# A change to a kernel

A Trainium2 kernel in raw Bass. Each change is traced through the code before it is run; then its result is given, and at the end why.

## The inputs

From the reference program:

~~~python
kernel_name = 'mk_conv_preact_d2_conv_nhwc768_r2_1bedc6'
~~~

The reference program's inputs, by name, type and shape:

~~~text
x: float32 [2, 48, 48, 384]
L0_conv_registers: float32 [16, 384]
L0_conv_qkv_w: float32 [1152, 384]
L0_conv_qkv_b: float32 [1152]
L0_conv_out_w: float32 [384, 384]
L0_conv_out_b: float32 [384]
L1_conv_router_w: float32 [4, 384]
L1_conv_router_b: float32 [4]
L1_conv_fc1_w: float32 [4, 96, 384]
L1_conv_fc1_b: float32 [4, 96]
L1_conv_fc2_w: float32 [4, 384, 96]
L1_conv_fc2_b: float32 [4, 384]
~~~

## The kernel

This version passes the check below. Parts that the changes do not touch are left out, as marked.

~~~python
# ... lines 1 to 7 stand in the diff
N = H * W
P = 128
KC = C // P
HEADS, DH = 4, 32
REGS = 16
WIN = 7
TR, TC = 8, 16
STRIPS, TPS = H // TR, W // TC
TILES = STRIPS * TPS
SN = TPS * P
RR, RC = TR + WIN - 1, TC + WIN - 1
RK = RR * RC
KEYS = RK + REGS
ROWS = (5, 5, 4)
LEN = (5 * RC, 5 * RC, 4 * RC + REGS)
AT = (0, 5 * RC, 10 * RC)
GROUPS, EPS = 32, 1e-5
WS = 16.0
SCORE = DH ** -0.5 / WS ** 2
EXPERTS, HID = 4, 96
LAST0 = H - TR - 3
PADROWS = LAST0 + RR - H
KPAD = PADROWS * W
STAGES = IMAGES * KC
GCH = 768
GN_STEPS = KC * (N // GCH)
def build(nc, x, wqkv, wo, fc1, fc2, rw, regs, qkb, bv, ob, fb1, fb2, rb, masks, gmat, ident, ident16, tri, out):
    ctx = ExitStack()
    with ctx:
        sb = lambda name, shape, dt=F32: ctx.enter_context(nc.sbuf_tensor(name, shape, dt))
        sem = lambda name: ctx.enter_context(nc.semaphore(name))
# ... lines 39 to 52 stand in the diff
        ID = sb("ID", [P, P])
        QT = sb("QT", [P, 2, 2, SN], F16)
        KT = sb("KT", [P, 2, 2, SN], F16)
        VT = sb("VT", [P, 2, TPS, P])
# ... lines 57 to 70 stand in the diff
        gs = cols["gs"].rearrange("p (c s) -> p c s", s=2)
        wraw = QS[:, 0:2 * 3 * KC * C].bitcast(F32)
        oraw = KS[:, 0:2 * KC * C].bitcast(F32)
        rraw = KS[:, 2 * KC * C:2 * KC * C + 2 * KC * REGS].bitcast(F32)
        vreg_sb = KS[:, 4096:4096 + 2 * C].bitcast(F32)
# ... lines 76 to 78 left out
        st6 = O32[:, :, :].rearrange("p t n -> p (t n)")[:, 0:KC * STRIPS * 6].rearrange("p (c s e) -> p c s e", c=KC, e=6)
# ... lines 80 to 83 left out
        f1raw = QS[:, 0:2 * KC * C].bitcast(F32)
        f2raw = QS[:, 2 * KC * C:4 * KC * C].bitcast(F32)
        rwraw = QS[:, 4 * KC * C:4 * KC * C + 2 * KC * EXPERTS].bitcast(F32)
        b2raw = QS[:, 4 * KC * C + 64:4 * KC * C + 64 + 2 * C].bitcast(F32)
        G2 = QS[:, 6 * KC * C:8 * KC * C].bitcast(F32).rearrange("p (k n) -> p k n", k=KC)
# ... lines 89 to 93 left out
        CX = k32[:, 4 * SN:4 * SN + 2 * C].rearrange("p (t n) -> p t n", t=2)
        r32 = k32[:, 6 * SN:]
# ... lines 96 to 107 left out
        CH = c16[:, 0:72].rearrange("p (t e) -> p t e", e=EXPERTS)
        CL = c16[:, 72:144].rearrange("p (t e) -> p t e", e=EXPERTS)
        CS = c16[:, 144:336].rearrange("p (t n) -> p t n", t=2)
        CT = c16[:, 336:336 + 2 * SN].rearrange("p (t n) -> p t n", t=2)
# ... lines 112 to 117 stand in the diff
        xh = lambda img, s, c, n0, n: XH[:, bass.ds(img * (2 * KC * N) + (s * KC + c) * N + n0, n)]
        S_BANK = lambda h: ps[:, h, :]
        T_BANK = lambda i: ps[:, 4 + i, :]
# ... lines 121 to 138 stand in the diff
            eng.wait_ge(sem, count)
        block = ctx.enter_context(nc.Block())
        def strip_walk(eng, st, body):
            t0, p0 = eng.snap(st * TILES), eng.snap(st * (TILES // 2))
            body(0, 0, t0, p0)
            with eng.Fori(0, 2) as m:
                t1, p1 = eng.snap(st * TILES + m * 6), eng.snap(st * (TILES // 2) + m * 3)
                body(1, m, t1, p1)
                body(2, m, t1, p1)
            t2, p2 = eng.snap(st * TILES), eng.snap(st * (TILES // 2))
            body(5, 0, t2, p2)
        def x_strip(img, a):
            base = X[:, :].rearrange("p (i k n) -> p i k n", i=IMAGES, k=KC)
            return base[:, bass.ds(img, 1), :, bass.ds(a * SN, SN)].rearrange("p i k n -> p (i k) n")
        def expert_walk(eng, img, hidden, result):
            def both(i, m, prior):
                n0 = eng.snap(img * STRIPS + m * 2)
# ... lines 156 to 159 left out
            with eng.Fori(0, 2) as m:
# ... lines 161 to 163 left out
            if result:
                result(5, eng.snap(img * STRIPS + 5), 5)
        ct_bank = ps[0:96, 5, 0:SN // 2].bitcast(F16)
        def flat(t, part):
            return t[:, part, :, :].rearrange("p k n -> p (k n)")
        def region_view(ap):
            return bass.AP(ap.tensor, ap.offset, [list(ap.ap[0]), [W, RR], [1, RC]])
        raster = lambda ap: ap.rearrange("p (b r c) -> p r b c", r=TR, b=TPS)
        @block.sync
        def _(sp):
            for img in range(IMAGES):
# ... lines 175 to 181 stand in the diff
                             zeros).then_inc(s["vpad"], 16)
            sp.wait_ge(s["vpad"], 32)
            sp.wait_ge(s["vr_sb"], 1)
# ... lines 185 to 240 stand in the diff
            for j in range(3):
                sp.dma_start(b2raw[DH * j:DH * j + EXPERTS, :], fb2).then_inc(s["b2_in"], 16)
            sp.dma_start(TRI.rearrange("p i j -> p (i j)"), tri).then_inc(s["tri_in"], 16)
            sp.dma_start(ID16, ident16).then_inc(s["id16_in"], 16)
            sp.dma_start(G2, gmat).then_inc(s["c2_in"], 16)
            with sp.Fori(0, IMAGES) as img:
                with sp.Fori(0, STRIPS) as a:
                    n = sp.snap(img * STRIPS + a)
                    sp.wait_ge(s["y_done"], n * KC + KC + CREDIT)
                    sp.dma_start(out[bass.ds(img, 1), :, :, bass.ds(a * SN, SN)].rearrange("i p k n -> (i p) k n"),
                                 x_strip(img, a)).then_inc(s["y_out"], 16)
# ... lines 252 to 258 stand in the diff
                                   (rb.partition_broadcast(P), cols["rb"], "b_in")):
                pool.dma_start(dst, src).then_inc(s[name], 16)
            def low_halves(img, n):
                for i in range(GN_STEPS):
                    c, n0 = divmod(i * GCH, N)
# ... lines 264 to 269 left out
            with pool.Fori(0, STAGES) as st:
                def split(i, m, tile0, pair0):
                    for b in range(TPS):
                        t = 3 * i + b
                        n0 = pool.snap(m * (2 * SN) + t * P)
                        counted(pool, s["norm"], done(tile0 + t))
                        hi, lo = OS[:, bass.ds(n0, P)], OS[:, bass.ds(n0 + N, P)]
                        nc.gpsimd.tensor_copy(hi, O32[:, t % 2, :]).then_inc(s["ohi"], 1)
                        pool.wait_ge(s["ohi"], tile0 + t + 1)
                        nc.gpsimd.tensor_tensor(lo, O32[:, t % 2, :], hi, ALU.subtract).then_inc(s["osplit"], 1)
                strip_walk(pool, st, split)
            pool.wait_ge(s["op_done"], STAGES * STRIPS + CREDIT)
            nc.gpsimd.memset(CS, 0.0).then_inc(s["csz"], 1)
            pool.wait_ge(s["csz"], 1)
            with pool.Fori(0, IMAGES) as img:
                low_halves(img, pool.snap(img + IMAGES))
                counted(pool, s["comb"], img + 1)
                with pool.Fori(0, STRIPS // 2) as m:
                    for i in range(2 * TPS):
                        tile = pool.snap(img * TILES + m * (2 * TPS) + i)
                        e0 = pool.snap(m * (2 * TPS * EXPERTS) + i * EXPERTS)
                        pool.wait_ge(s["cb_mm"], gone(tile))
                        one = lambda ap: ap.rearrange("p t e -> p (t e)")[:, bass.ds(e0, EXPERTS)]
                        nc.gpsimd.tensor_copy(CX[:, i % 2, :].rearrange("p (e h) -> p e h", e=EXPERTS),
                                              one(CB).unsqueeze(2).broadcast_to([P, EXPERTS, HID]))
                        for j, part in enumerate((CH, CL, CH)):
                            last = nc.gpsimd.tensor_copy(CS[:, i % 2, DH * j:DH * j + EXPERTS], one(part))
                        last.then_inc(s["cx_cs"], 1)
                        if i % TPS == TPS - 1:
                            for k in range(KC):
                                unit = pool.snap(img * (STRIPS * KC) + m * (2 * KC) + (i // TPS * KC + k))
                                pool.wait_ge(s["hf"], done(unit))
                                pool.wait_ge(s["hh"], unit + 1)
                                nc.gpsimd.tensor_tensor(HW[:, i // TPS, 1, k, :], HF[:, (i // TPS * 3 + k) % 2, :],
                                                        HW[:, i // TPS, 0, k, :], ALU.subtract).then_inc(s["hl"], 1)
        @block.vector
        def _(dve):
# ... lines 307 to 313 stand in the diff
                    k[0] += 1
                    ins.then_inc(s["chain"], 1)
                    counted(dve, s["chain"], base + k[0])
                return link, k
# ... lines 318 to 322 left out
            V.tensor_scalar(cols["qkb16"], cols["qkb"], WS, None, ALU.mult).then_inc(s["b16"], 1)
# ... lines 324 to 340 left out
            def group_norm(img, n, link):
# ... lines 342 to 349 left out
                V.tensor_tensor(mv[:, :, 1], mv[:, :, 1], cols["sq"], ALU.add).then_inc(s["gn_st"], 1)
                dve.wait_ge(s["gn_mm"], n + 1)
                link(V.tensor_copy(cols["gs"], ps[:, 7, 0:2 * KC]))
                link(V.tensor_tensor(cols["sq"], gs[:, :, 0], gs[:, :, 0], ALU.mult))
                V.scalar_tensor_tensor(out=cols["var"], in0=gs[:, :, 1], scalar=EPS, in1=cols["sq"],
                                       op0=ALU.add, op1=ALU.subtract).then_inc(s["gn_var"], 1)
                dve.wait_ge(s["gn_sd"], n + 1)
                link(V.reciprocal(cols["rstd"], cols["sd"]))
                V.scalar_tensor_tensor(out=cols["nb"], in0=gs[:, :, 0], scalar=-1.0, in1=cols["rstd"],
                                       op0=ALU.mult, op1=ALU.mult).then_inc(s["gn_par"], 1)
                dve.wait_ge(s["gn_par"], n + 1)
                for i in range(GN_STEPS):
                    c, n0 = divmod(i * GCH, N)
                    if not (isinstance(n, int) and n * GN_STEPS + i < 2):
                        dve.wait_ge(s["gn_lo"], n * GN_STEPS + max(i - 1, 0))
                    V.tensor_scalar(gtmp[:, i % 2, :], xs(img, c, n0, GCH), cols["rstd"][:, c:c + 1],
                                    cols["nb"][:, c:c + 1], ALU.mult, ALU.add).then_inc(s["gn_t"], 1)
            GN_LINKS = 6
            for img in range(IMAGES):
                link, k = chain(img * (GN_LINKS + 1))
                dve.wait_ge(s[f"x_in{img}"], 16 * KC)
                group_norm(img, img, link)
                dve.wait_ge(s["gn_hi"], GN_STEPS * (img + 1))
                dve.wait_ge(s["gn_t"], GN_STEPS * (img + 1))
                for c in range(KC):
# ... lines 375 to 391 stand in the diff
                dve.wait_ge(s["rbs"], tile0 + t + 1)
                dve.wait_ge(s["osplit"], gone(tile0 + t))
                V.tensor_tensor(O32[:, p, :], O_BANK(p)[:, 0:P], RB[:, p, :], ALU.mult).then_inc(s["norm"], 1)
            with dve.Fori(0, IMAGES) as img:
                with dve.Fori(0, KC) as g:
                    st = dve.snap(img * KC + g)
                    with dve.Fori(0, STRIPS // 2) as m:
                        for i in (0, 1):
# ... lines 400 to 431 stand in the diff
                                normalise(t - 1, tile0)
                    strip_walk(dve, st, step)
                    normalise(TILES - 1, dve.snap(st * TILES))
                    with dve.Fori(0, STRIPS // 2) as m:
                        for i in (0, 1):
                            n = dve.snap(st * STRIPS + m * 2 + i)
                            dve.wait_ge(s["op_mm"], n + 1)
                            for j in range(KC):
                                xj = xs(img, j, m * (2 * SN) + i * SN, SN)
                                last = V.scalar_tensor_tensor(out=xj, in0=ps[:, 3 * i + j, 0:SN], scalar=1 / WS, in1=xj,
                                                              op0=ALU.mult, op1=ALU.add)
                            last.then_inc(s["op_done"], 1)
            dve.wait_ge(s["op_done"], STAGES * STRIPS + CREDIT)
# ... lines 445 to 454 left out
            with dve.Fori(0, IMAGES) as img:
                link, k = chain(dve.snap(img * LINKS + BASE))
                group_norm(img, dve.snap(img + IMAGES), link)
                dve.wait_ge(s["lg_mm"], img * TILES + TILES)
# ... lines 459 to 464 left out
                pair = [P, TILES, EXPERTS, EXPERTS]
# ... lines 466 to 482 left out
                def weigh(i, n, a):
                    dve.wait_ge(s["cb_mm"], n * TPS + TPS + CREDIT)
                    for k_ in range(KC):
                        u, unit = (3 * i + k_) % 2, n * KC + k_
                        dve.wait_ge(s["ge"], done(unit))
                        dve.wait_ge(s["hl"], gone(unit))
                        V.tensor_tensor(HF[:, u, :], ps[:, 2 + k_, 0:SN], GE[:, u, :], ALU.mult).then_inc(s["hf"], 1)
                def result(i, n, a):
                    for j in range(KC):
                        xj = xs(img, j, a * SN, SN)
                        dve.wait_ge(s["y_mm"], n * KC + j + 1 + Y_CREDIT)
                        V.scalar_tensor_tensor(out=xj, in0=ps[:, 6 + (3 * i + j) % 2, 0:SN], scalar=1 / WS, in1=xj,
                                               op0=ALU.mult, op1=ALU.add).then_inc(s["y_done"], 1)
                expert_walk(dve, img, weigh, result)
        @block.scalar
        def _(act):
# ... lines 499 to 505 left out
            for g in range(KC):
                last = A(KR[:, 0, g, :], ps[:, 0, REGS * g:REGS * (g + 1)], ACT.Identity,
                         bias=cols["qkb16"][:, KC + g:KC + g + 1])
            last.then_inc(s["kr_hi"], 1)
            def group_norm(img, n):
                act.wait_ge(s["gn_var"], n + 1)
                A(cols["sd"], cols["var"], ACT.Sqrt).then_inc(s["gn_sd"], 1)
                act.wait_ge(s["gn_par"], n + 1)
                for i in range(GN_STEPS):
                    c, n0 = divmod(i * GCH, N)
                    A(xh(img, 0, c, n0, GCH), xs(img, c, n0, GCH), ACT.Identity, bias=cols["nb"][:, c:c + 1],
                      scale=cols["rstd"][:, c:c + 1]).then_inc(s["gn_hi"], 1)
# ... lines 518 to 530 stand in the diff
                act.wait_ge(s["pv"], done(tile0 + t))
                nc.scalar.copy(RB[:, t % 2, :], O_BANK(t % 2)[:, P:2 * P]).then_inc(s["rbs"], 1)
            with act.Fori(0, IMAGES) as img:
                with act.Fori(0, KC) as g:
                    st = act.snap(img * KC + g)
                    with act.Fori(0, STRIPS // 2) as m:
                        for i in (0, 1):
# ... lines 538 to 548 stand in the diff
                        for b in range(TPS):
                            t = 3 * i + b
                            exps(t, tile0, (0, 1))
                            keys_out(t, tile0, 0)
# ... lines 553 to 556 left out
                    strip_walk(act, st, step)
                    rb_out(TILES - 1, act.snap(st * TILES))
# ... lines 559 to 564 left out
            for j in range(3):
                last = A(B2[DH * j:DH * j + EXPERTS, :], b2raw[DH * j:DH * j + EXPERTS, :], ACT.Copy, scale=WS)
            last.then_inc(s["b2s"], 1)
            with act.Fori(0, IMAGES) as img:
                group_norm(img, act.snap(img + IMAGES))
                act.wait_ge(s["ex_in"], img + 1)
                A(EX, EX, ACT.Exp).then_inc(s["ex_out"], 1)
                def hidden(i, n, a):
                    for k_ in range(KC):
                        u, unit = (3 * i + k_) % 2, n * KC + k_
                        act.wait_ge(s["h_mm"], unit + 1)
# ... lines 576 to 582 stand in the diff
                        u, unit = (3 * i + k_) % 2, n * KC + k_
                        act.wait_ge(s["hf"], done(unit))
                        nc.scalar.copy(HW[:, i % 2, 0, k_, :], HF[:, u, :]).then_inc(s["hh"], 1)
                expert_walk(act, img, hidden, None)
        @block.tensor
        def _(pe):
            mm = nc.tensor.matmul
            def split_product(bank, lhsT, rhs, steps=KC, finish=True):
                for k in range(steps):
                    for n, (a, b) in enumerate(((0, 0), (0, 1), (1, 0))):
                        last = mm(bank, lhsT(a, k), rhs(b, k), start=(k == 0 and n == 0),
# ... lines 594 to 597 left out
            for g in range(KC):
                last = split_product(ps[:, 0, REGS * g:REGS * (g + 1)], lambda a, k: WQ[:, a, k, C + g * P:C + (g + 1) * P],
                                     lambda b, k: RG[:, b, k, :])
            last.then_inc(s["kr_mm"], 1)
            split_product(ps[0:REGS, 1, 0:C], lambda a, k: RG[:, a, k, :], lambda b, k: WQ[:, b, k, 2 * C:3 * C]
                          ).then_inc(s["vr_mm"], 1)
            def group_means(n, G):
                pe.wait_ge(s["gn_st"], n + 1)
                for j in range(KC):
                    for k in range(KC):
                        last = mm(ps[:, 7, 2 * j:2 * j + 2], G[:, k, j * P:(j + 1) * P], mv[:, k, :], start=(k == 0), stop=(k == KC - 1))
                last.then_inc(s["gn_mm"], 1)
            pe.wait_ge(s["c_in"], 16)
            for img in range(IMAGES):
                group_means(img, G)
            pe.wait_ge(s["kr_lo"], 1)
# ... lines 614 to 642 stand in the diff
                    for h in range(HEADS):
                        mm(O_BANK(p)[DH * h:DH * (h + 1), 0:P], VR[0:LEN[c], p, c, DH * h:DH * (h + 1)],
                           PT[0:LEN[c], p, h, c * P:(c + 1) * P], start=(c == 0), stop=(c == 2))
                nc.tensor.transpose(O_BANK(p)[:, P:2 * P], RX[:, p, :], ID[:, :]).then_inc(s["pv"], 1)
            with pe.Fori(0, IMAGES) as img:
                with pe.Fori(0, KC) as g:
                    st = pe.snap(img * KC + g)
                    counted(pe, s["gn_lo"], img * GN_STEPS + GN_STEPS)
                    counted(pe, s["op_done"], st * STRIPS + CREDIT)
                    with pe.Fori(0, STRIPS // 2) as m:
                        for i in (0, 1):
                            n = pe.snap(st * STRIPS + m * 2 + i)
                            x_ = lambda b, k: xh(img, b, k, m * (2 * SN) + i * SN, SN)
                            pe.wait_ge(s["q_lo"], gone(n))
                            split_product(ps[:, 3 * i, 0:SN], lambda a, k: WQ[:, a, k, bass.ds(g * P, P)], x_).then_inc(s["q_mm"], 1)
                            pe.wait_ge(s["k_lo"], gone(n))
                            split_product(ps[:, 3 * i + 1, 0:SN], lambda a, k: WQ[:, a, k, bass.ds(g * P + C, P)],
                                          lambda b, k: raster(x_(b, k))).then_inc(s["k_mm"], 1)
                            pe.wait_ge(s["v_sb"], gone(n))
                            for b_ in range(TPS):
                                last = split_product(ps[:, 3 * i + 2, P * b_:P * (b_ + 1)],
                                                     lambda a, k: xh(img, a, k, m * (2 * SN) + (i * SN + b_ * P), P),
                                                     lambda b, k: WQ[:, b, k, bass.ds(g * P + 2 * C, P)])
                            last.then_inc(s["v_mm"], 1)
# ... lines 667 to 681 stand in the diff
                            nxt = None
                            if t < TILES - 1:
                                a1 = i + (b + 1) // TPS
                                if a1 == 0 or a1 == 5:
                                    row0 = 0 if a1 == 0 else LAST0
# ... lines 687 to 696 stand in the diff
                    values(TILES - 1, pe.snap(st * TILES), pe.snap(st * (TILES // 2)))
                    counted(pe, s["osplit"], st * TILES + TILES + CREDIT)
                    with pe.Fori(0, STRIPS // 2) as m:
                        for i in (0, 1):
                            n = pe.snap(st * STRIPS + m * 2 + i)
                            pe.wait_ge(s["op_done"], gone(n))
                            for j in range(KC):
                                last = split_product(ps[:, 3 * i + j, 0:SN],
                                                     lambda a, k: WO[:, a, :, :].rearrange("p k n -> p (k n)")[:, bass.ds(g * C + j * P, P)],
                                                     lambda b, k: OS[:, bass.ds(m * (2 * SN) + (i * SN + b * N), SN)], steps=1)
                            last.then_inc(s["op_mm"], 1)
            pe.wait_ge(s["c2_in"], 16)
            pe.wait_ge(s["op_done"], STAGES * STRIPS + CREDIT)
            pe.wait_ge(s["flo"], 4)
            pe.wait_ge(s["id16_in"], 16)
            with pe.Fori(0, IMAGES) as img:
                pe.wait_ge(s["y_done"], img * (STRIPS * KC) + CREDIT)
                group_means(pe.snap(img + IMAGES), G2)
                counted(pe, s["gn_lo"], img * GN_STEPS + (IMAGES + 1) * GN_STEPS)
                with pe.Fori(0, TILES) as t:
                    last = split_product(ps[:, 7, bass.ds(t * EXPERTS, EXPERTS)], lambda a, k: xh(img, a, k, t * P, P),
                                         lambda b, k: RWs[:, b, k, :])
                    last.then_inc(s["lg_mm"], 1)
                def hidden(i, n, a):
                    for b in range(TPS):
                        t = 3 * i + b
# ... lines 723 to 729 stand in the diff
                    a_ = a
                    for k_ in range(KC):
                        u = (3 * i + k_) % 2
                        pe.wait_ge(s["ge"], gone(n * KC + k_))
                        split_product(ps[:, u, 0:SN], lambda a, k: W1[:, a, k, k_ * P:(k_ + 1) * P],
                                      lambda b, k: xh(img, b, k, a_ * SN, SN)).then_inc(s["h_mm"], 1)
# ... lines 736 to 742 stand in the diff
                        split_product(bank, lambda a, k: W2[:, a, k, j * P:(j + 1) * P],
                                      lambda b, k: HW[:, i % 2, b, k, :], finish=False)
# ... lines 745 to 751 stand in the diff
        w = np.clip(q - WIN // 2, 0, size - WIN)[:, None]
        k = start + np.arange(region)[None, :]
        return (k >= w) & (k < w + WIN)
    rows = [near(H, TR, RR, 0, 0), near(H, TR, RR, TR, TR - 3), near(H, TR, RR, H - TR, LAST0)]
    cols = [near(W, TC, RC, TC * b, 13 * b) for b in range(TPS)]
    out = np.zeros((9, P, KEYS), np.float32)
    for a in range(3):
# ... lines 759 to 768 stand in the diff
    def rows(w):
        w = np.asarray(w)
        return np.ascontiguousarray(w.reshape(-1, P, w.shape[-1]).transpose(1, 0, 2))
# ... lines 772 to 774 left out
    def column(b):
        return np.ascontiguousarray(np.asarray(b).reshape(-1, P).T)
    x = np.asarray(x)
    xc = x.reshape(IMAGES, STRIPS, TR, TPS, TC, KC, P).transpose(0, 6, 5, 1, 3, 2, 4).reshape(IMAGES, P, KC, N)
    qkv_b = np.asarray(L0_conv_qkv_b)
    group = np.arange(C) // (C // GROUPS)
    gmat = (group[:, None] == group[None, :]).astype(np.float32) / np.float32(C // GROUPS)
    tri = np.broadcast_to(np.tril(np.ones((EXPERTS, EXPERTS), np.float32), -1).reshape(1, -1), (P, EXPERTS ** 2))
    arrays = {
        "x": np.ascontiguousarray(xc),
        "wqkv": flat(np.asarray(L0_conv_qkv_w).T), "wo": flat(np.asarray(L0_conv_out_w).T),
# ... lines 786 to 802 left out
~~~

## The check

Each version is built for the chip and then run in the instruction-level simulator with its race detector on. The run must end, and the outputs must be finite and agree with the reference within bounds. A version can fail by a data race, a semaphore race, a deadlock, NaN or inf, wrong values, a read of memory that it has not written, or a refusal by the build. The simulator fills memory that was never written with NaN and refuses most reads of bytes that still belong to an earlier tile.

## Change 1, to the kernel above

~~~diff
--- before.py
+++ after.py
@@ -1,7 +1,7 @@
 import concourse.bass as bass
 import concourse.mybir as mybir
 from contextlib import ExitStack
-F32, F16, BF16 = mybir.dt.float32, mybir.dt.float16, mybir.dt.bfloat16
+F32, F16, BF16, U16 = mybir.dt.float32, mybir.dt.float16, mybir.dt.bfloat16, mybir.dt.uint16
 ALU, ACT = mybir.AluOpType, mybir.ActivationFunctionType
 AX = mybir.AxisListType.X
 IMAGES, H, W, C = 2, 48, 48, 384
@@ -39,14 +39,15 @@
         X = sb("X", [P, IMAGES * KC * N])
         XH = sb("XH", [P, IMAGES * 2 * KC * N], F16)
         QS = sb("QS", [P, HEADS * N], F16)
-        KS = sb("KS", [P, HEADS * (N + REGS) + KPAD], F16)
+        KS = sb("KS", [P, HEADS * N + KPAD], F16)
+        KRS = sb("KRS", [P, HEADS, KC, REGS], F16)
         WQ = sb("WQ", [P, 2, KC, 3 * C], F16)
         WO = sb("WO", [P, 2, KC, C], F16)
         OS = sb("OS", [P, 2 * N], F16)
         PT = sb("PT", [P, 2, HEADS, C])
         PR = sb("PR", [P, 2, KEYS])
         VR = sb("VR", [P, 2, 3, P])
-        MK = sb("MK", [P, 2, KEYS], BF16)
+        MK = sb("MK", [P, 2, TPS, KEYS], U16)
         O32 = sb("O32", [P, 2, P])
         RB = sb("RB", [P, 2, P])
         RX = sb("RX", [P, 2, P])
@@ -57,14 +58,14 @@
         BV = sb("BV", [P, C])
         KR = sb("KR", [P, 2, KC, REGS], F16)
         RG = sb("RG", [P, 2, KC, REGS], F16)
-        SM = sb("SM", [P, 160])
+        SM = sb("SM", [P, 116])
         ps = ctx.enter_context(nc.psum_tensor("ps", [P, 8, 512], F32))
         cols, at = {}, 0
         for name, n in (("qkb", 6), ("qkb16", 6), ("ob", 3), ("fb1", 3), ("rb", 4), ("mv", 6), ("sq", 3),
-                        ("gs", 6), ("var", 3), ("sd", 3), ("rstd", 3), ("nb", 3), ("negm", 8), ("rs", 8), ("credit", 16)):
+                        ("gs", 6), ("var", 3), ("sd", 3), ("rstd", 3), ("nb", 3), ("negm", 8), ("rs", 8), ("credit", 48)):
             cols[name] = SM[:, at:at + n]
             at += n
-        assert at <= 160
+        assert at <= 116
         negm = cols["negm"].rearrange("p (t h) -> p t h", t=2)
         rs = cols["rs"].rearrange("p (t h) -> p t h", t=2)
         mv = cols["mv"].rearrange("p (c s) -> p c s", s=2)
@@ -112,6 +113,8 @@
         ID16 = c16[:, 336 + 2 * SN:336 + 2 * SN + P]
         vscr = nc.dram_tensor("vscr", [N + PADROWS * W, P], F32, kind="Internal").ap()
         vrscr = nc.dram_tensor("vrscr", [REGS, C], F32, kind="Internal").ap()
+        qkscr = nc.dram_tensor("qkscr", [2, 2, P, N], F16, kind="Internal").ap()
+        krscr = nc.dram_tensor("krscr", [2, P, KC * REGS], F16, kind="Internal").ap()
         v_rows = vscr.rearrange("(r c) d -> r c d", c=W)
         v_tiles = vscr[0:N, :].rearrange("(a r b c) d -> a b r c d", r=TR, b=TPS, c=TC)
         xs = lambda img, c, n0, n: X[:, bass.ds(img * (KC * N) + c * N + n0, n)]
@@ -121,18 +124,19 @@
         O_BANK = lambda i: ps[:, 6 + i, :]
         names = """w_in wo_in r_in c_in b_in id_in whi wlo wohi wolo rhi rlo b16 kr_mm kr_hi kr_lo vr_mm vr_sb vr_out
             x_in0 x_in1 chain gn_st gn_mm gn_var gn_sd gn_par gn_hi gn_t gn_lo
-            q_mm k_mm v_mm q_hi k_hi q_lo k_lo v_sb kreg_in vreg_in pv norm ohi osplit rinv rbs op_mm op_done
+            q_mm k_mm v_mm q_hi k_hi q_lo k_lo v_sb q_in k_in kr_out krs_in vreg_in m_inner m_first m_next m_last pv norm ohi osplit rinv rbs op_mm op_done
             f_in fhi flo b2_in b2z b2s tri_in id16_in lg_mm ex_in ex_out comb csz cx_cs cb_mm ct_sb kpad vpad c2_in
             h_mm ge hf hh hl y_mm y_done y_out""".split()
         s = {n: sem(n) for n in names}
-        q_in, k_in, v_out, m_in, v_in = ([sem(f"{n}{i}") for i in (0, 1)] for n in ("q_in", "k_in", "v_out", "m_in", "v_in"))
+        q_out, k_out, v_out, v_in = ([sem(f"{n}{i}") for i in (0, 1)] for n in ("q_out", "k_out", "v_out", "v_in"))
         s_mm, ttr, exd, trd, evd = ([sem(f"{n}{h}") for h in range(HEADS)] for n in ("s_mm", "ttr", "exd", "trd", "evd"))
         CREDIT = 2
         credited = [s[n] for n in ("q_lo", "k_lo", "v_sb", "pv", "norm", "osplit", "op_done", "cb_mm", "ge", "hf", "hl",
-                                   "y_done")] + [ttr[3]]
+                                   "y_done", "q_in", "k_in", "ct_sb")] + q_out + k_out + v_out + v_in + s_mm + exd + trd + evd
         gone = lambda n: n + 1
         done = lambda n: n + 1 + CREDIT
-        Y_CREDIT = KC
+        start = lambda n: n + CREDIT
+        Y_CREDIT = 2 * KC
         def counted(eng, sem, count, least=1):
             count = eng.to_reg(count)
             eng.wait_ge(sem, least)
@@ -175,7 +179,7 @@
                 for c in range(KC):
                     sp.dma_start(xs(img, c, 0, N), x[img, :, c, :]).then_inc(s[f"x_in{img}"], 16)
             sp.wait_ge(s["kpad"], 1)
-            zeros = KS[:, HEADS * (N + REGS):].bitcast(F32)
+            zeros = KS[:, HEADS * N:].bitcast(F32)
             half = KPAD // 2
             for i in (0, 1):
                 sp.dma_start(vscr[N + half * i:N + half * (i + 1), :].rearrange("r d -> (r d)").rearrange("(p n) -> p n", p=P),
@@ -185,56 +189,73 @@
             sp.dma_start(vrscr, vreg_sb[0:REGS, :]).then_inc(s["vr_out"], 16)
             sp.wait_ge(s["vr_out"], 16)
             sp.wait_ge(s["kr_lo"], 1)
+            sp.dma_start(krscr.rearrange("s p n -> p s n"), KR[:, :, :, :].rearrange("p s k r -> p s (k r)")).then_inc(s["kr_out"], 16)
+            sp.wait_ge(s["kr_out"], 16)
+            for j, part in enumerate((0, 1, 0)):
+                sp.dma_start(KRS[DH * j:DH * (j + 1), :, :, :].rearrange("d h k r -> d h (k r)"),
+                             krscr[part].rearrange("(h d) n -> d h n", d=DH)).then_inc(s["krs_in"], 16)
+            sp.dma_start(MK[:, 0, :, :], masks[TPS:2 * TPS].rearrange("b p n -> p b n")).then_inc(s["m_inner"], 16)
             with sp.Fori(0, IMAGES) as img:
                 with sp.Fori(0, KC) as g:
                     st = sp.snap(img * KC + g)
+                    sp.wait_ge(ttr[3], st * TILES + CREDIT)
+                    sp.dma_start(MK[:, 1, :, :], masks[0:TPS].rearrange("b p n -> p b n")).then_inc(s["m_first"], 16)
                     sp.wait_ge(s["pv"], st * TILES + CREDIT)
                     for i in (0, 1):
                         sp.dma_start(VR[4 * RC:4 * RC + REGS, i, 2, :], vrscr[:, bass.ds(g * P, P)]).then_inc(s["vreg_in"], 16)
-                        sp.wait_ge(v_in[i], st * (TILES // 2 * 48))
+                        counted(sp, v_in[i], st * (TILES // 2 * 48) + CREDIT)
                     for h in range(HEADS):
-                        sp.wait_ge(s_mm[h], st * TILES)
-                    for j, part in enumerate((0, 1, 0)):
-                        for h in range(HEADS):
-                            sp.dma_start(KS[DH * j:DH * (j + 1), h * (N + REGS) + N:(h + 1) * (N + REGS)],
-                                         KR[DH * h:DH * (h + 1), part, :, :].rearrange("p k r -> p (k r)")[:, bass.ds(g * REGS, REGS)]
-                                         ).then_inc(s["kreg_in"], 16)
-                    with sp.Fori(0, STRIPS // 2) as m:
+                        sp.wait_ge(s_mm[h], st * TILES + CREDIT)
+                    def pair(m):
+                        use = sp.snap(st * (STRIPS // 2) + m)
+                        sp.wait_ge(s["q_in"], use * 48 + CREDIT)
+                        sp.wait_ge(s["k_in"], use * 48 + CREDIT)
                         for i in (0, 1):
-                            a = sp.snap(m * 2 + i)
                             n = sp.snap(st * STRIPS + m * 2 + i)
-                            counted(sp, s["q_hi"], n + 1)
-                            sp.wait_ge(s["q_lo"], done(n))
-                            for j, part in enumerate((0, 0, 1)):
-                                for h in range(HEADS):
-                                    sp.dma_start(QS[DH * j:DH * (j + 1), bass.ds(a * SN + h * N, SN)],
-                                                 QT[DH * h:DH * (h + 1), i, part, :]).then_inc(q_in[i], 16)
-                            counted(sp, s["k_hi"], n + 1)
-                            sp.wait_ge(s["k_lo"], done(n))
-                            for j, part in enumerate((0, 1, 0)):
-                                for h in range(HEADS):
-                                    sp.dma_start(KS[DH * j:DH * (j + 1), bass.ds(a * SN + h * (N + REGS), SN)],
-                                                 KT[DH * h:DH * (h + 1), i, part, :]).then_inc(k_in[i], 16)
-                            sp.wait_ge(s["v_sb"], done(n))
+                            for q, (stage, name, full, moved) in enumerate(((QT, "q", q_out, s["q_lo"]), (KT, "k", k_out, s["k_lo"]))):
+                                counted(sp, s[name + "_hi"], n + 1)
+                                counted(sp, moved, done(n))
+                                sp.dma_start(qkscr[q].rearrange("s p n -> p s n")[:, :, bass.ds(m * (2 * SN) + i * SN, SN)],
+                                             stage[:, i, :, :]).then_inc(full[i], 16)
+                            counted(sp, s["v_sb"], done(n))
                             for b in range(TPS):
-                                sp.dma_start(v_tiles[bass.ds(a, 1), b].rearrange("a r c d -> (a r) c d"),
+                                sp.dma_start(v_tiles[bass.ds(m * 2 + i, 1), b].rearrange("a r c d -> (a r) c d"),
                                              VT[:, i, b, :]).then_inc(v_out[i], 16)
-                    for i in (0, 1):
-                        counted(sp, v_out[i], st * (STRIPS // 2 * 48) + STRIPS // 2 * 48, STRIPS // 2 * 48)
-                    def region(i, m, tile0, pair0):
+                        for q, (stack, full, name, parts) in enumerate(((QS, q_out, "q_in", (0, 0, 1)), (KS, k_out, "k_in", (0, 1, 0)))):
+                            for i in (0, 1):
+                                counted(sp, full[i], use * 16 + 16 + CREDIT, 16)
+                            for j, part in enumerate(parts):
+                                sp.dma_start(stack[DH * j:DH * (j + 1), 0:HEADS * N].rearrange("d (h n) -> d h n", h=HEADS)[
+                                                 :, :, bass.ds(m * (2 * SN), 2 * SN)],
+                                             qkscr[q, part].rearrange("(h d) n -> d h n", d=DH)[:, :, bass.ds(m * (2 * SN), 2 * SN)]
+                                             ).then_inc(s[name], 16)
+                        for i in (0, 1):
+                            counted(sp, v_out[i], use * 48 + 48 + CREDIT, 48)
+                    def region(t, row0, tile0):
+                        sp.wait_ge(s["pv"], gone(tile0 + t))
+                        x0 = 13 * (t % TPS)
+                        for c in range(3):
+                            sp.dma_start(VR[0:ROWS[c] * RC, t % 2, c, :],
+                                         v_rows[bass.ds(row0 + 5 * c, ROWS[c]), x0:x0 + RC, :]).then_inc(v_in[t % 2], 16)
+                    def regions(i, m, tile0, pair0):
                         row0 = 0 if i == 0 else LAST0 if i == 5 else sp.snap(m * (2 * TR) + (i * TR - 3))
-                        kind = 0 if i == 0 else 2 if i == 5 else 1
                         for b in range(TPS):
-                            t = 3 * i + b
-                            sp.wait_ge(ttr[3], gone(tile0 + t))
-                            sp.dma_start(MK[:, t % 2, :], masks[TPS * kind + b]).then_inc(m_in[t % 2], 16)
-                            sp.wait_ge(s["pv"], gone(tile0 + t))
-                            for c in range(3):
-                                sp.dma_start(VR[0:ROWS[c] * RC, t % 2, c, :],
-                                             v_rows[bass.ds(row0 + 5 * c, ROWS[c]), 13 * b:13 * b + RC, :]
-                                             ).then_inc(v_in[t % 2], 16)
-                    strip_walk(sp, st, region)
-            sp.wait_ge(s_mm[3], STAGES * TILES)
+                            t = TPS * i + b
+                            if t >= 2:
+                                region(t, row0, tile0)
+                        if i == 1:
+                            sp.wait_ge(ttr[3], done(tile0 + TPS))
+                            sp.dma_start(MK[:, 1, 0, :], masks[bass.ds(m * TPS + TPS, 1)].rearrange("a p n -> (a p) n")).then_inc(s["m_next"], 16)
+                        if i == 0:
+                            sp.wait_ge(ttr[3], done(tile0 + (TPS - 1)))
+                            sp.dma_start(MK[:, 1, 1:TPS, :], masks[2 * TPS + 1:3 * TPS].rearrange("b p n -> p b n")).then_inc(s["m_last"], 16)
+                    with sp.Fori(0, STRIPS // 2 - 1) as m:
+                        pair(m)
+                    for t in (0, 1):
+                        region(t, 0, sp.snap(st * TILES))
+                    pair(STRIPS // 2 - 1)
+                    strip_walk(sp, st, regions)
+            sp.wait_ge(s_mm[3], STAGES * TILES + CREDIT)
             sp.wait_ge(s["op_done"], STAGES * STRIPS + CREDIT)
             for src, dst in ((fc1, f1raw), (fc2, f2raw), (rw, rwraw)):
                 sp.dma_start(dst, src).then_inc(s["f_in"], 16)
@@ -252,7 +273,7 @@
             sp.wait_ge(s["y_out"], 16 * IMAGES * STRIPS)
         @block.gpsimd
         def _(pool):
-            nc.gpsimd.memset(KS[:, HEADS * (N + REGS):], 0.0).then_inc(s["kpad"], 1)
+            nc.gpsimd.memset(KS[:, HEADS * N:], 0.0).then_inc(s["kpad"], 1)
             for src, dst, name in ((wqkv, wraw, "w_in"), (regs, rraw, "r_in"), (gmat, G, "c_in"), (wo, oraw, "wo_in"),
                                    (ident, ID[:, :], "id_in"), (bv.partition_broadcast(P), BV[:, :], "b_in"),
                                    (qkb, cols["qkb"], "b_in"), (ob, cols["ob"], "b_in"), (fb1, cols["fb1"], "b_in"),
@@ -307,7 +328,7 @@
             V = nc.vector
             for i, x_ in enumerate(credited):
                 V.memset(cols["credit"][:, i:i + 1], 0.0).then_inc(x_, CREDIT)
-            V.memset(cols["credit"][:, 15:16], 0.0).then_inc(s["y_mm"], Y_CREDIT)
+            V.memset(cols["credit"][:, 47:48], 0.0).then_inc(s["y_mm"], Y_CREDIT)
             def chain(base):
                 k = [0]
                 def link(ins):
@@ -375,17 +396,15 @@
                     last = V.tensor_scalar(xs(img, c, 0, N), xs(img, c, 0, N), cols["ob"][:, c:c + 1], None, ALU.add)
                 link(last)
                 assert k[0] == GN_LINKS + 1
-            def maxima(t, tile0, pair0, heads):
+            def maxima(t, tile0, mask, heads):
                 p = t % 2
                 for h in heads:
-                    counted(dve, s_mm[h], tile0 + t + 1)
-                    if h == 0:
-                        counted(dve, m_in[p], (pair0 + t // 2 + 1) * 16, 16)
-                    V.tensor_tensor_reduce(out=S_BANK(h)[:, 0:KEYS], in0=S_BANK(h)[:, 0:KEYS], in1=MK[:, p, :],
+                    counted(dve, s_mm[h], done(tile0 + t))
+                    V.tensor_tensor_reduce(out=S_BANK(h)[:, 0:KEYS], in0=S_BANK(h)[:, 0:KEYS], in1=mask.bitcast(BF16),
                                            scale=-SCORE, scalar=3e38, op0=ALU.add, op1=ALU.min,
                                            accum_out=negm[:, p, h:h + 1]).then_inc(ttr[h], 1)
             def keys_out(t, tile0, h):
-                dve.wait_ge(trd[h], tile0 + t + 1)
+                dve.wait_ge(trd[h], done(tile0 + t))
                 V.tensor_copy(PT[:, t % 2, h, :], T_BANK(h % 2)[:, 0:C]).then_inc(evd[h], 1)
             def normalise(t, tile0):
                 p = t % 2
@@ -400,32 +419,40 @@
                             n = dve.snap(st * STRIPS + m * 2 + i)
                             use = dve.snap(st * (STRIPS // 2) + m)
                             dve.wait_ge(s["q_hi"], n + 1)
-                            dve.wait_ge(q_in[i], use * (16 * 12))
+                            dve.wait_ge(q_out[i], use * 16 + CREDIT)
                             V.scalar_tensor_tensor(out=QT[:, i, 1, :], in0=ps[:, 3 * i, 0:SN],
                                                    scalar=cols["qkb16"][:, bass.ds(g, 1)], in1=QT[:, i, 0, :],
                                                    op0=ALU.add, op1=ALU.subtract).then_inc(s["q_lo"], 1)
                             dve.wait_ge(s["k_hi"], n + 1)
-                            dve.wait_ge(k_in[i], use * (16 * 12))
+                            dve.wait_ge(k_out[i], use * 16 + CREDIT)
                             V.scalar_tensor_tensor(out=KT[:, i, 1, :], in0=ps[:, 3 * i + 1, 0:SN],
                                                    scalar=cols["qkb16"][:, bass.ds(g + KC, 1)], in1=KT[:, i, 0, :],
                                                    op0=ALU.add, op1=ALU.subtract).then_inc(s["k_lo"], 1)
                             dve.wait_ge(s["v_mm"], n + 1)
-                            dve.wait_ge(v_out[i], use * (16 * TPS))
+                            dve.wait_ge(v_out[i], use * 48 + CREDIT)
                             V.scalar_tensor_tensor(out=VT[:, i, :, :], in0=ps[:, 3 * i + 2, 0:SN].rearrange("p (b n) -> p b n", b=TPS),
                                                    scalar=1 / WS, in1=BV[:, bass.ds(g * P, P)].unsqueeze(1).broadcast_to([P, TPS, P]),
                                                    op0=ALU.mult, op1=ALU.add).then_inc(s["v_sb"], 1)
-                    maxima(0, dve.snap(st * TILES), dve.snap(st * (TILES // 2)), range(HEADS))
+                    dve.wait_ge(s["m_inner"], 16)
+                    dve.wait_ge(s["m_first"], st * 16 + 16)
+                    maxima(0, dve.snap(st * TILES), MK[:, 1, 0, :], range(HEADS))
                     def step(i, m, tile0, pair0):
                         for b in range(TPS):
                             t = 3 * i + b
                             more = t < TILES - 1
+                            a1, b1 = divmod(t + 1, TPS)
+                            mask = MK[:, 0 if a1 in (1, 2) else 1, b1, :]
+                            if a1 == 3:
+                                dve.wait_ge(s["m_next"], st * 32 + m * 16 + 16)
+                            elif t == TILES - TPS:
+                                dve.wait_ge(s["m_last"], st * 16 + 16)
                             if more:
-                                maxima(t + 1, tile0, pair0, (0, 1))
+                                maxima(t + 1, tile0, mask, (0, 1))
                             keys_out(t, tile0, 1)
                             if more:
-                                maxima(t + 1, tile0, pair0, (2, 3))
+                                maxima(t + 1, tile0, mask, (2, 3))
                             keys_out(t, tile0, 3)
-                            dve.wait_ge(exd[3], tile0 + t + 1)
+                            dve.wait_ge(exd[3], done(tile0 + t))
                             V.reciprocal(RX[:, t % 2, :].rearrange("p (h d) -> p h d", h=HEADS),
                                          rs[:, t % 2, :].unsqueeze(2).broadcast_to([P, HEADS, DH])).then_inc(s["rinv"], 1)
                             if t:
@@ -518,13 +545,13 @@
             for img in range(IMAGES):
                 group_norm(img, img)
             def keys_out(t, tile0, h):
-                act.wait_ge(trd[h], tile0 + t + 1)
+                act.wait_ge(trd[h], done(tile0 + t))
                 nc.scalar.copy(PT[:, t % 2, h, :], T_BANK(h % 2)[:, 0:C]).then_inc(evd[h], 1)
             def exps(t, tile0, heads):
                 p = t % 2
                 for h in heads:
                     act.wait_ge(ttr[h], tile0 + t + 1 + (CREDIT if h == 3 else 0))
-                    act.wait_ge(trd[(h + 2) % 4], tile0 + t + (1 if h >= 2 else 0))
+                    act.wait_ge(trd[(h + 2) % 4], start(tile0 + t + (1 if h >= 2 else 0)))
                     A(PR[:, h % 2, :], S_BANK(h)[:, 0:KEYS], ACT.Exp, bias=negm[:, p, h:h + 1], scale=-1.0,
                       accum_out=rs[:, p, h:h + 1]).then_inc(exd[h], 1)
             def rb_out(t, tile0):
@@ -538,11 +565,11 @@
                             n = act.snap(st * STRIPS + m * 2 + i)
                             use = act.snap(st * (STRIPS // 2) + m)
                             counted(act, s["q_mm"], n + 1)
-                            act.wait_ge(q_in[i], use * (16 * 12))
+                            act.wait_ge(q_out[i], use * 16 + CREDIT)
                             A(QT[:, i, 0, :], ps[:, 3 * i, 0:SN], ACT.Identity, bias=cols["qkb16"][:, bass.ds(g, 1)]
                               ).then_inc(s["q_hi"], 1)
                             counted(act, s["k_mm"], n + 1)
-                            act.wait_ge(k_in[i], use * (16 * 12))
+                            act.wait_ge(k_out[i], use * 16 + CREDIT)
                             A(KT[:, i, 0, :], ps[:, 3 * i + 1, 0:SN], ACT.Identity,
                               bias=cols["qkb16"][:, bass.ds(g + KC, 1)]).then_inc(s["k_hi"], 1)
                     def step(i, m, tile0, pair0):
@@ -576,7 +603,7 @@
                         act.wait_ge(s["hf"], gone(unit))
                         A(GE[:, u, :], ps[:, u, 0:SN], ACT.Gelu, bias=cols["fb1"][:, k_:k_ + 1], scale=1 / WS
                           ).then_inc(s["ge"], 1)
-                    act.wait_ge(s["y_mm"], n * KC)
+                    act.wait_ge(s["y_mm"], n * KC + KC)
                     act.wait_ge(s["cb_mm"], n * TPS + TPS + CREDIT)
                     nc.scalar.copy(CT[0:96, i % 2, :], ct_bank).then_inc(s["ct_sb"], 1)
                     for k_ in range(KC):
@@ -614,29 +641,29 @@
             pe.wait_ge(s["vr_sb"], 1)
             pe.wait_ge(s["wolo"], 1)
             pe.wait_ge(s["id_in"], 16)
-            def scores(t, m, tile0, h, row0, b):
-                pe.wait_ge(exd[h], tile0 + t)
+            def scores(t, m, tile0, g, h, row0, b):
+                pe.wait_ge(exd[h], start(tile0 + t))
                 q = QS[0:96, bass.ds(m * (2 * SN) + (h * N + t * P), P)]
-                k0 = h * (N + REGS) + 13 * b
+                k0 = h * N + 13 * b
                 span = (RR - 1) * W + RC
                 if isinstance(row0, int):
                     base = KS[0:96, k0 + row0 * W:k0 + row0 * W + span]
                 else:
                     base = KS[0:96, bass.ds(row0 * W + k0, span)]
                 mm(S_BANK(h)[:, 0:RK], q, region_view(base), start=True, stop=True)
-                mm(S_BANK(h)[:, RK:KEYS], q, KS[0:96, h * (N + REGS) + N:(h + 1) * (N + REGS)], start=True, stop=True
+                mm(S_BANK(h)[:, RK:KEYS], q, KRS[0:96, h, :, :].rearrange("p k r -> p (k r)")[:, bass.ds(g * REGS, REGS)], start=True, stop=True
                    ).then_inc(s_mm[h], 1)
             def transposes(t, tile0, h):
-                pe.wait_ge(exd[h], tile0 + t + 1)
-                pe.wait_ge(evd[(h + 2) % 4], tile0 + t + (1 if h >= 2 else 0))
+                pe.wait_ge(exd[h], done(tile0 + t))
+                pe.wait_ge(evd[(h + 2) % 4], start(tile0 + t + (1 if h >= 2 else 0)))
                 for c in range(3):
                     last = nc.tensor.transpose(T_BANK(h % 2)[0:LEN[c], c * P:(c + 1) * P], PR[:, h % 2, AT[c]:AT[c] + LEN[c]], ID[:, :])
                 last.then_inc(trd[h], 1)
             def values(t, tile0, pair0):
                 p = t % 2
                 for h in range(HEADS):
-                    pe.wait_ge(evd[h], tile0 + t + 1)
-                pe.wait_ge(v_in[p], (pair0 + t // 2 + 1) * 48)
+                    pe.wait_ge(evd[h], done(tile0 + t))
+                pe.wait_ge(v_in[p], start((pair0 + t // 2 + 1) * 48))
                 pe.wait_ge(s["norm"], gone(tile0 + t))
                 pe.wait_ge(s["rinv"], tile0 + t + 1)
                 for c in range(3):
@@ -667,15 +694,14 @@
                     strips = pe.snap(st * STRIPS + STRIPS + CREDIT)
                     for name in ("q_lo", "k_lo", "v_sb"):
                         pe.wait_ge(s[name], strips)
-                    for i in (0, 1):
-                        pe.wait_ge(q_in[i], st * (3 * 192) + 3 * 192)
-                        pe.wait_ge(k_in[i], st * (3 * 192) + 3 * 192)
-                    pe.wait_ge(s["kreg_in"], st * 192 + 192)
+                    for name in ("q_in", "k_in"):
+                        pe.wait_ge(s[name], st * (3 * 48) + (2 * 48 + CREDIT))
+                    pe.wait_ge(s["krs_in"], 48)
                     pe.wait_ge(s["vreg_in"], st * 32 + 32)
                     pe.wait_ge(s["kpad"], 1)
                     pe.wait_ge(s["gn_lo"], IMAGES * GN_STEPS)
                     for h in range(HEADS):
-                        scores(0, 0, pe.snap(st * TILES), h, 0, 0)
+                        scores(0, 0, pe.snap(st * TILES), g, h, 0, 0)
                     def step(i, m, tile0, pair0):
                         for b in range(TPS):
                             t = 3 * i + b
@@ -687,10 +713,13 @@
                                 else:
                                     row0 = pe.snap(m * (2 * TR) + (a1 * TR - 3)) if not isinstance(m, int) else a1 * TR - 3
                                 nxt = (row0, (b + 1) % TPS)
+                            if i == 2 and b == 0:
+                                for name in ("q_in", "k_in"):
+                                    pe.wait_ge(s[name], st * (3 * 48) + (3 * 48 + CREDIT))
                             for h in range(HEADS):
                                 transposes(t, tile0, h)
                                 if nxt:
-                                    scores(t + 1, m, tile0, h, *nxt)
+                                    scores(t + 1, m, tile0, g, h, *nxt)
                                 if h == 1 and t:
                                     values(t - 1, tile0, pair0)
                     strip_walk(pe, st, step)
@@ -723,7 +752,7 @@
                         pe.wait_ge(s["cx_cs"], n * TPS + b + 1)
                         if b == 0:
                             pe.wait_ge(s["hf"], n * KC + CREDIT)
-                            pe.wait_ge(s["ct_sb"], n)
+                            pe.wait_ge(s["ct_sb"], start(n))
                         for j in range(KC):
                             nc.tensor.transpose(ps[:, 2 + j, b * P:(b + 1) * P], CX[:, t % 2, j * P:(j + 1) * P], ID[:, :])
                         nc.tensor.transpose(ct_bank[:, b * P:(b + 1) * P], CS[:, t % 2, :], ID16).then_inc(s["cb_mm"], 1)
@@ -736,7 +765,7 @@
                 def result(i, n, a):
                     pe.wait_ge(s["hl"], n * KC + KC + CREDIT)
                     pe.wait_ge(s["hh"], n * KC + KC)
-                    pe.wait_ge(s["ct_sb"], n + 1)
+                    pe.wait_ge(s["ct_sb"], done(n))
                     for j in range(KC):
                         bank = ps[:, 6 + (3 * i + j) % 2, 0:SN]
                         pe.wait_ge(s["y_done"], gone(n * KC + j))
@@ -745,7 +774,6 @@
                         mm(bank, B2[0:96, j * P:(j + 1) * P], CT[0:96, i % 2, :], start=False, stop=True).then_inc(s["y_mm"], 1)
                 expert_walk(pe, img, hidden, result)
 def tile_masks():
-    import ml_dtypes
     import numpy as np
     def near(size, tile, region, first, start):
         q = first + np.arange(tile)
@@ -759,10 +787,9 @@
         for b in range(3):
             ok = rows[a][:, None, :, None] & cols[b][None, :, None, :]
             out[3 * a + b, :, :RK] = np.where(ok.reshape(P, RK), 0.0, -1e30)
-    return out.astype(ml_dtypes.bfloat16)
+    return (out.view(np.uint32) >> 16).astype(np.uint16)
 def kernel(x, L0_conv_registers, L0_conv_qkv_w, L0_conv_qkv_b, L0_conv_out_w, L0_conv_out_b, L1_conv_router_w,
            L1_conv_router_b, L1_conv_fc1_w, L1_conv_fc1_b, L1_conv_fc2_w, L1_conv_fc2_b):
-    import ml_dtypes
     import numpy as np
     import concourse.bacc as bacc
     from concourse.bass_utils import run_bass_kernel_spmd
~~~

### Trace

1. The hunks in order.
   - Imports gain `U16`.
   - KS loses its register columns, which move to a new `KRS`. MK becomes `[P, 2, TPS, KEYS]` U16. SM shrinks to 116 columns, 48 of them `credit`.
   - `qkscr` and `krscr` are new DRAM scratch.
   - Semaphores: `q_in`/`k_in` become single; `q_out`, `k_out`, `m_inner`, `m_first`, `m_next`, `m_last`, `kr_out`, `krs_in` appear; `m_in` and `kreg_in` go. The `credited` list is rewritten, `start` is added, and Y_CREDIT doubles.
   - The sync queue loads KRS, keeps inner masks resident in MK slot 0, reloads slot 1 by phase, and moves q and k through `qkscr` in strip pairs.
   - The pool memset follows the new KS tail.
   - Vector, scalar and tensor waits gain CREDIT; `maxima` takes a mask view; `scores` takes `g` and reads KRS.
   - `tile_masks` returns uint16.

2. Space, in bytes per partition. X and XH are 55296 each, 110592 together. QS 18432 makes 129024. KS is (9216 + 144) × 2 = 18720, giving 147744. KRS 384 gives 148128, WQ 13824 gives 161952, WO 4608 gives 166560, OS 9216 gives 175776. PT 12288 gives 188064, PR 2592 gives 190656, VR 3072 gives 193728, MK 3888 gives 197616. O32, RB and RX, 3072 together, give 200688; ID 512 gives 201200; QT, KT and VT, 9216 together, give 210416. BV 1536, KR 192, RG 192 and SM 464 bring it to 212800. The Trainium skill's SBUF page leaves about 208 KiB, 212992 bytes, after the descriptor scratch. The sum fits with little to spare, which likely explains the trimmed SM.

3. SM columns: 6+6+3+3+4+6+3+6+3+3+3+3+8+8 = 65, plus 48 = 113, under the `assert at <= 116`. Credit entries: 15 names, 8 from `q_out`, `k_out`, `v_out`, `v_in`, and 16 from `s_mm`, `exd`, `trd`, `evd`, so 39. They write columns 0 to 38, and `y_mm` uses column 47. No overlap.

4. Mask contents and order. Slot 0 holds masks 3..5. Slot 1 starts as masks 0..2. `m_next` puts mask 3 (m=0), then mask 6 (m=1), into `MK[:, 1, 0, :]`; `m_last` puts masks 7..8 in the rest. On the vector side `divmod(t + 1, TPS)` at t=2 gives (1, 0), slot 0; at t=8 gives (3, 0), slot 1, so tile 9 gets mask 3 and, on the second trip, tile 15 gets mask 6. At t=15 and 16 it picks masks 7 and 8. The selection is right. The bitcast from U16 to BF16 keeps the element size, and truncating -1e30 leaves a very negative mask value.

5. Which semaphore guards the slot 1 rewrites? Each uses `ttr[3]`: `sp.wait_ge(ttr[3], st * TILES + CREDIT)`, `sp.wait_ge(ttr[3], done(tile0 + TPS))` and `sp.wait_ge(ttr[3], done(tile0 + (TPS - 1)))`. All three add CREDIT = 2, so `ttr[3]` must have been raised by 2 at the start.

6. Is it? The old list ended `"y_done")] + [ttr[3]]`. The new one ends `"q_in", "k_in", "ct_sb")] + q_out + k_out + v_out + v_in + s_mm + exd + trd + evd`. The tuple of lists is `s_mm, ttr, exd, trd, evd`; `ttr` is the one absent. The initial credit comes from `for i, x_ in enumerate(credited): V.memset(...).then_inc(x_, CREDIT)`, which now never reaches `ttr[3]`. The only other printed increment is `.then_inc(ttr[h], 1)` in `maxima`. So `ttr[3]` starts at 0.

7. First trip, st = 0. After KRS and `m_inner`, sync runs `sp.wait_ge(ttr[3], st * TILES + CREDIT)`, that is `ttr[3] >= 2`. The next instruction on that queue is the DMA that raises `m_first`, followed by everything that loads QS, KS and VR. Vector runs `dve.wait_ge(s["m_first"], st * 16 + 16)`, 16, immediately before `maxima(0, ...)`, the first instruction that can raise `ttr[3]`. Vector therefore needs `m_first`, and sync needs two vector increments before it can issue that DMA. Neither side can move.

8. Could anything before `maxima(0)` free the pair? The vector projection loop only touches QT, KT and VT, raising `q_lo`, `k_lo`, `v_sb`. Its later trips also block, because `dve.wait_ge(q_out[i], use * 16 + CREDIT)` at m=1 needs 18 while the stuck sync queue has moved nothing and the count is 2. So vector does not even reach the mask wait: scalar's `q_out` wait at use=1 blocks as well. The cycle is longer but the same: sync on `ttr[3]`, vector on sync.

9. The scalar side agrees that a credit was expected: `act.wait_ge(ttr[h], tile0 + t + 1 + (CREDIT if h == 3 else 0))` wants `ttr[3] >= 3` for tile 0, which would be three maxima for one tile.

10. Remaining places, briefly. Of the other credited waits, these match the list: `s_mm` uses `done`, `exd`, `trd` and `evd` use `done` or `start`, and `q_in` wants 3 × 48 + 2 at the last pair, where three DMAs of 16 per pair over three pairs make 144 plus 2. `krs_in` at 48 matches three DMAs. Y_CREDIT = 6 with `act.wait_ge(s["y_mm"], n * KC + KC)`: for n = 1 that is 6, met by the credit, and for n = 2 it is 9, met after strip 0's three products. That is two-slot reuse of CT, so the count is right. The lines between the array dictionary and the run, which set the masks' DRAM type, are left out.

11. Weighing: space closes narrowly, and the mask schedule holds. The dropped `ttr[3]` credit stops the sync queue on its first stage on every schedule, before any attention value is formed. The forecast is a hang.

Verdict before the run: it deadlocks (chance of passing: 3 in 100).

### Result

The version deadlocked.

~~~text
DeadlockException: Deadlock detected!
simulate(): machine quiescent with 6 timeline(s) still parked — deadlock:
  Core 0: SP waits for DVE, DVE waits for ACT, ACT waits for SP.
  The program has branches, so an instruction said to be still to come may never run.
  Core 0: SP is stuck at I-91 (DMACopy, kernel.py:202): ttr3 (Sem197) is 0 and must be >= 2. DVE I-5802 (ISA, kernel.py:403) would add 1, but comes 31 instructions after I-5580, where DVE is stuck; 11 more instructions would add to it.
  Core 0: DVE is stuck at I-5580 (FusedRegOps, just before kernel.py:423): q_hi (Sem133) is 2 and must be >= 3. ACT I-2478 (Activation, kernel.py:569) adds 1 on each pass of its loop, and ACT is stuck in that loop at I-5631; 1 more instruction would add to it.
  Core 0: ACT is stuck at I-5631 (FusedRegOps, just before kernel.py:569): q_out0 (Sem182) is 2 and must be >= 18. SP I-144 (DMACopy, kernel.py:218) would add 16, but comes 18 instructions after I-91, where SP is stuck; 1 more instruction would add to it.
  Core 0: PL is stuck at I-655 (TensorCopy, kernel.py:298): norm (Sem148) is 2 and must be >= 3. DVE I-1565 (TensorTensor, kernel.py:413) would add 1, but comes 66 instructions after I-5580, where DVE is stuck; 11 more instructions would add to it.
  Core 0: PE is stuck at I-5652 (FusedRegOps, just before kernel.py:620): q_lo (Sem135) is 4 and must be >= 5. DVE I-1453 (TensorScalarPtr, kernel.py:423) adds 1 on each pass of its loop, and DVE is stuck in that loop at I-5580; 1 more instruction would add to it.
~~~

## Why change 1 failed

Another version passed the same check. Against the failing version:

~~~diff
--- before.py
+++ after.py
@@ -132,7 +132,7 @@
         s_mm, ttr, exd, trd, evd = ([sem(f"{n}{h}") for h in range(HEADS)] for n in ("s_mm", "ttr", "exd", "trd", "evd"))
         CREDIT = 2
         credited = [s[n] for n in ("q_lo", "k_lo", "v_sb", "pv", "norm", "osplit", "op_done", "cb_mm", "ge", "hf", "hl",
-                                   "y_done", "q_in", "k_in", "ct_sb")] + q_out + k_out + v_out + v_in + s_mm + exd + trd + evd
+                                   "y_done", "q_in", "k_in", "ct_sb")] + [ttr[3]] + q_out + k_out + v_out + v_in + s_mm + exd + trd + evd
         gone = lambda n: n + 1
         done = lambda n: n + 1 + CREDIT
         start = lambda n: n + CREDIT
@@ -223,14 +223,14 @@
                                              VT[:, i, b, :]).then_inc(v_out[i], 16)
                         for q, (stack, full, name, parts) in enumerate(((QS, q_out, "q_in", (0, 0, 1)), (KS, k_out, "k_in", (0, 1, 0)))):
                             for i in (0, 1):
-                                counted(sp, full[i], use * 16 + 16 + CREDIT, 16)
+                                counted(sp, full[i], use * 16 + 16 + CREDIT, 16 + CREDIT)
                             for j, part in enumerate(parts):
                                 sp.dma_start(stack[DH * j:DH * (j + 1), 0:HEADS * N].rearrange("d (h n) -> d h n", h=HEADS)[
                                                  :, :, bass.ds(m * (2 * SN), 2 * SN)],
                                              qkscr[q, part].rearrange("(h d) n -> d h n", d=DH)[:, :, bass.ds(m * (2 * SN), 2 * SN)]
                                              ).then_inc(s[name], 16)
                         for i in (0, 1):
-                            counted(sp, v_out[i], use * 48 + 48 + CREDIT, 48)
+                            counted(sp, v_out[i], use * 48 + 48 + CREDIT, 48 + CREDIT)
                     def region(t, row0, tile0):
                         sp.wait_ge(s["pv"], gone(tile0 + t))
                         x0 = 13 * (t % TPS)
~~~

The cause is a missing credit. The rewritten `credited` list drops `[ttr[3]]`: it ends `+ q_out + k_out + v_out + v_in + s_mm + exd + trd + evd`. The loop `V.memset(...).then_inc(x_, CREDIT)` therefore never raises it.

At stage 0 the new `sp.wait_ge(ttr[3], st * TILES + CREDIT)` needs 2, and the message reads 0. SP parks at I-91, before any q or k transfer.

ACT and DVE finish the first trip of the projection loop on the credits alone. On the second trip ACT needs `q_out[i]` at 1 × 16 + 2 = 18 and finds 2, because only SP's transfers add to it. DVE then needs `q_hi` at 3 and finds 2, because only ACT adds to it. DVE's `maxima`, the only remaining increment of `ttr[3]`, lies behind that wait. So SP waits on DVE, DVE on ACT and ACT on SP.

In the earlier passing kernel `+ [ttr[3]]` supplied the credit. Hunk 1 of the repair restores it and cures the cycle: the first wait is met by 2.

The deciding rule comes from the code: a wait that counts a credit needs that credit to be given. A chip would be harmed too (not run): the Trainium skill's page on debugging hangs lists unsatisfiable semaphore waits as a cause of hangs.

The trace in hindsight. Step 6 decided it, with "`ttr` is the one absent"; the message confirms it with `ttr3` at 0 against 2.

Step 7's "Neither side can move" puts vector at the `m_first` wait; step 8 corrects that.

Step 8 names the wrong vector wait: "because `dve.wait_ge(q_out[i], use * 16 + CREDIT)` at m=1 needs 18". DVE parks earlier, at `q_hi`, 2 against 3; ACT is the one at 18. "vector on sync" thus omits ACT from the cycle.

The 212800 bytes, the 39 credit columns and the mask picks recount correctly. The result leaves the mask schedule untested, since no tile's `maxima` ran.

To carry over. When a change rewrites a list of semaphores that start with a credit, compare old and new members one by one, and check that every wait which adds the credit, including newly added waits, names a semaphore still on the list.
